# A change to a kernel

A Trainium2 kernel in Tile for eight cores. Each change is traced through the code before it is run; then its result is given, and at the end why.

## The inputs

From the reference program:

~~~python
kernel_name = 'mk_conv_attn_hybrid_d2_conv_nhwc256_r2_eed214'
~~~

The reference program's inputs, by name, type and shape, before any split over the cores:

~~~text
x: bfloat16 [4, 48, 48, 128]
L0_conv_sin: bfloat16 [48, 48, 16]
L0_conv_cos: bfloat16 [48, 48, 16]
L0_conv_mask: bfloat16 [8, 2304, 2304]
L0_conv_Wq: bfloat16 [128, 128]
L0_conv_bq: bfloat16 [128]
L0_conv_Wk: bfloat16 [128, 128]
L0_conv_bk: bfloat16 [128]
L0_conv_Wv: bfloat16 [128, 128]
L0_conv_bv: bfloat16 [128]
L0_conv_dw_w: bfloat16 [5, 5, 1, 128]
L0_conv_dw_b: bfloat16 [128]
L0_conv_Wo: bfloat16 [128, 128]
L0_conv_bo: bfloat16 [128]
L1_attn_Wq: bfloat16 [128, 128]
L1_attn_bq: bfloat16 [128]
L1_attn_Wk: bfloat16 [128, 128]
L1_attn_bk: bfloat16 [128]
L1_attn_Wv: bfloat16 [128, 128]
L1_attn_bv: bfloat16 [128]
L1_ffn_Wr: bfloat16 [128, 8]
L1_ffn_br: bfloat16 [8]
L1_ffn_W1: bfloat16 [8, 128, 256]
L1_ffn_b1: bfloat16 [8, 256]
L1_ffn_W2: bfloat16 [8, 256, 128]
L1_ffn_b2: bfloat16 [8, 128]
L1_ffn_gamma: bfloat16 [128]
L1_ffn_beta: bfloat16 [128]
~~~

## The kernel

This version passes the check below. Parts that the changes do not touch are left out, as marked.

~~~python
import concourse.bass as bass
import concourse.tile as tile
from concourse import mybir
from concourse.masks import make_identity
DT = mybir.dt
BF = DT.bfloat16
F32 = DT.float32
AF = mybir.ActivationFunctionType
ALU = mybir.AluOpType
AX = mybir.AxisListType
GROUPS = [list(range(8))]
NT = 2304
HS = 31
RT = 62
NTL = 38
# ... lines 16 to 22 stand in the diff
        "L0_conv_mask": (ax, None, None),
        "L0_conv_Wq": (None, ax),
        "L0_conv_Wk": (None, ax),
        "L0_conv_bq": (ax,),
        "L0_conv_bk": (ax,),
        "L0_conv_Wv": (None, ax),
        "L0_conv_bv": (ax,),
        "L0_conv_dw_w": (None, None, None, ax),
        "L0_conv_dw_b": (ax,),
    }
def kernel(tc, ins, outs):
    nc = tc.nc
    pid = nc.partition_id()
    half = pid % 2
    bo = pid // 2
    x = ins["x"]
    xf = x[:, :, :, :].rearrange("b h w c -> (b h w) c")
    outf = outs[0][:, :, :, :].rearrange("b h w c -> (b h w) c")
    const = tc.sbuf_pool(name="const", bufs=1)
    cp = const.__enter__()
    dram = tc.tile_pool(name="dram", bufs=1, space=bass.MemoryType.DRAM)
    dp = dram.__enter__()
    def cct(shape, dtype, name):
        return cp.tile(shape, dtype, name=name)
    ident = cct([128, 128], BF, "ident")
    make_identity(nc, ident[:])
    identf = cct([128, 128], F32, "identf")
    nc.gpsimd.tensor_copy(identf[:], ident[:])
    ones = cct([128, 128], BF, "ones")
    nc.gpsimd.memset(ones[:], 1.0)
    onesf = cct([128, 128], F32, "onesf")
    nc.gpsimd.memset(onesf[:], 1.0)
    eps5 = cct([128, 1], F32, "eps5")
    nc.gpsimd.memset(eps5[:], 1e-5)
    id4 = cct([128, 4, 128], BF, "id4")
    nc.gpsimd.tensor_copy(id4[:], ident[:].unsqueeze(1).to_broadcast([128, 4, 128]))
    mhalf = cct([128, 18], F32, "mhalf")
    nc.gpsimd.memset(mhalf[:], -0.5)
    Osb = cct([128, NPAD], BF, "osb")
# ... lines 62 to 69 stand in the diff
    xoO = cct([128, 9, 128], BF, "xoO")
    LPoO = cct([128, 9, 128], BF, "LPoO")
    wo = cct([128, 128], BF, "wo")
    bor = cct([1, 3, 128], BF, "bor")
    bvr = cct([1, 3, 128], BF, "bvr")
    wqk = cct([128, 3, 128], BF, "wqk")
    brw = cct([1, 4, 128], BF, "brw")
    wT = cct([128, 2, 128], BF, "wT")
    wTd = cct([128, 128], F32, "wTd")
    wT0 = cct([128, 1], F32, "wT0")
    gneg = cct([128, 1], F32, "gneg")
    G = cct([128, 128], BF, "G")
    bqf = cct([128, 1], F32, "bqf")
    gcol = cct([128, 1], F32, "gcol")
    vgb = cct([128, 3, 128], F32, "vgb")
    W1 = cct([128, 8, 256], BF, "W1")
    W2 = cct([128, 8, 2, 128], BF, "W2")
    b1r = cct([16, 128], BF, "b1r")
    b1 = cct([128, 8, 2], F32, "b1")
    b2r = cct([1, 8, 128], BF, "b2r")
    wrb = cct([128, 8], BF, "wrb")
    wr = cct([128, 8], F32, "wr")
    brb = cct([1, 8], BF, "brb")
    br = cct([1, 8], F32, "br")
# ... lines 94 to 100 stand in the diff
    Q = [lc.tile([128, 2, 2, 32], BF, name=f"q{j}") for j in range(NQ)]
    VA = lc.tile([128, 18, 4, 32], BF, name="va")
    C = lc.tile([128, NT], BF, name="c")
    QXN = (15, NTL - 15)
    QX1 = [lc.tile([128, 2, RT * n], BF, name=f"qx{j}") for j, n in enumerate(QXN)]
    dm = lc.tile([128, 2, 32], BF, name="dm")
    mask = ins["L0_conv_mask"]
    def load_kp(t):
        for h in range(2):
            m0 = t * RT + HS * h
            r = min(HS, NT - m0)
            if r > 0:
                nc.sync.dma_start(out=KP[t % NKP][64 * h + 33:64 * h + 33 + r], in_=mask[0, m0:m0 + r, :].unsqueeze(1).to_broadcast([r, 2, NT]))
    pro = tc.sbuf_pool(name="pro", bufs=1)
    pp = pro.__enter__()
    with tc.sbuf_pool(name="pro2", bufs=2) as pp2, tc.psum_pool(name="props", bufs=1) as ps:
        xt = [pp2.tile([128, 18, 128], BF, name=f"xt{b}", bufs=1) for b in range(4)]
        sc2 = pp2.tile([128, 2, 18, 16], BF, name="sc2", bufs=1)
        wsm = pp.tile([128, 2, 16], BF, name="wsm")
        brow = pp.tile([1, 4, 16], BF, name="brow")
        wvh = pp.tile([128, 16], BF, name="wvh")
        dww = pp.tile([25, 16], BF, name="dww")
        def load_x(b, eng):
            eng.dma_start(out=xt[b][:], in_=xf[b * NT:(b + 1) * NT, :].rearrange("(p i) c -> p i c", i=18))
        load_x(0, nc.sync)
        load_x(1, nc.scalar)
        load_x(2, nc.sync)
        for k, nm in enumerate(("L0_conv_cos", "L0_conv_sin")):
            nc.sync.dma_start(out=sc2[:, k], in_=ins[nm][:, :, :].rearrange("h w d -> (h w) d").rearrange("(p i) d -> p i d", i=18))
        load_x(3, nc.scalar)
        nc.scalar.dma_start(out=wsm[:, 0, :], in_=ins["L0_conv_Wq"][:, :])
        nc.scalar.dma_start(out=wsm[:, 1, :], in_=ins["L0_conv_Wk"][:, :])
        for k, nm in enumerate(("L0_conv_bq", "L0_conv_bk", "L0_conv_bv", "L0_conv_dw_b")):
            nc.sync.dma_start(out=brow[:, k, :], in_=ins[nm][:].unsqueeze(0))
        nc.scalar.dma_start(out=wvh[:], in_=ins["L0_conv_Wv"][:, :])
        nc.scalar.dma_start(out=dww[:], in_=ins["L0_conv_dw_w"][:, :, :, :].rearrange("a b o c -> (a b o) c"))
        WB = pp.tile([128, 2, 2, 2, 2, 16], BF, name="WB")
        fl = pp.tile([128, 2, 512], BF, name="fl")
        nc.vector.memset(fl[:, 0], -1.0)
        nc.vector.memset(fl[:, 1], 1.0)
# ... lines 141 to 146 stand in the diff
            nc.vector.memset(QX1[1][64 * h:64 * h + 32, :, NT - HS - RT * QXN[0]:], 0.0)
        gm = pp.tile([128, 128], F32, name="gm")
        nc.gpsimd.memset(gm[:], 0.25)
        gmv = gm[:].rearrange("p (g f) -> p g f", f=4)
        nc.gpsimd.affine_select(out=gmv, in_=gmv, compare_op=ALU.is_ge, fill=0.0, base=0,
                                pattern=[[-4, 32], [0, 4]], channel_multiplier=1)
        nc.gpsimd.affine_select(out=gmv, in_=gmv, compare_op=ALU.is_ge, fill=0.0, base=3,
                                pattern=[[4, 32], [0, 4]], channel_multiplier=-1)
        nc.gpsimd.memset(VA[:], 0.0)
        nc.gpsimd.memset(VA[:, :, :, 16:17], 1.0)
        WVP = pp.tile([128, 4, 2, 4, 16], BF, name="WVP")
        nc.gpsimd.memset(WVP[:], 0.0)
        VP = pp.tile([128, 53, 52], BF, name="VP")
        nc.gpsimd.memset(VP[:], 0.0)
        for b in range(4):
            nc.gpsimd.tensor_copy(WVP[:, b, :, b, :], wvh[:].unsqueeze(1).to_broadcast([128, 2, 16]))
        dw8 = pp.tile([25, 8, 16], BF, name="dw8")
        nc.gpsimd.tensor_copy(dw8[:], dww[:].unsqueeze(1).to_broadcast([25, 8, 16]))
        wr4 = pp.tile([128, 2, 2, 16], BF, name="wr4")
        BR = pp.tile([1, 4, 8, 16], BF, name="BR")
        br4 = pp.tile([1, 2, 2, 16], BF, name="br4")
        def rot4(dst, src, eng):
            for s, f in ((0, 1.0), (1, 0.25)):
                eng.tensor_scalar_mul(dst[:, 0, s, :], src[:, s, :], f)
                d2 = dst[:, 1, s, :].rearrange("p (i two) -> p i two", two=2)
                s2 = src[:, s, :].rearrange("p (i two) -> p i two", two=2)
                eng.tensor_scalar_mul(d2[:, :, 0], s2[:, :, 1], -f)
                eng.tensor_scalar_mul(d2[:, :, 1], s2[:, :, 0], f)
        mv = pp.tile([128, 4, 2], F32, name="mv")
        xT = [pp.tile([128, 128, 18], BF, name=f"xT{b}") for b in range(4)]
        xn = [xT[b][:].rearrange("c p i -> c (p i)") for b in range(4)]
        CS = [pp2.tile([128, 128, 18], BF, name=f"CS{k}", bufs=1) for k in range(2)]
        def batch_in(b):
            st = pp2.tile([128, 6, 6], F32, name="st")
            for g in range(3):
                tp = ps.tile([128, 6, 128], BF, name="tp", tag="tp", bufs=4)
                for i in range(6):
                    nc.tensor.transpose(tp[:, i, :], xt[b][:, g * 6 + i, :], ident[:])
                for s in range(2):
                    nc.vector.bn_stats(st[:, g * 2 + s, :], tp[:, s * 3:(s + 1) * 3, :].rearrange("c i p -> c (i p)"))
                nc.scalar.copy(xT[b][:, :, g * 6:(g + 1) * 6], tp[:].rearrange("c i p -> c p i"))
            nc.vector.bn_aggr(mv[:, b, :], st[:].rearrange("p a b -> p (a b)"))
        def tables(k):
            sc8 = pp2.tile([128, 18, 8, 16], BF, name="sc8", bufs=1)
            nc.vector.tensor_copy(sc8[:], sc2[:, k].unsqueeze(2).to_broadcast([128, 18, 8, 16]))
            for g in range(3):
                tp = ps.tile([128, 6, 128], BF, name="tp", tag="tp", bufs=4)
# ... lines 194 to 249 stand in the diff
                    for j in js:
                        nc.sync.dma_start(out=KP[j][64 * h:64 * h + 32, p, a:b], in_=C[64 + 32 * p:96 + 32 * p, a:b])
        def spread_q(j):
            a = RT * QXN[0] * j
# ... lines 254 to 260 stand in the diff
            ab = []
            for r in range(2):
                pj = ps.tile([128, 512], F32, name=f"pj{r}", tag=f"pj{r}")
                for e in range(2):
                    for s in range(2):
# ... lines 266 to 273 stand in the diff
                spread_q(0)
# ... lines 275 to 281 stand in the diff
        dwT = pp.tile([128, 3, 5], F32, name="dwT")
        wpv = wps[:, 0:25].rearrange("p (a b) -> p a b", b=5)
        nc.gpsimd.memset(dwT[:, 2, :], 0.0)
        for j in range(3):
            nc.vector.tensor_copy(dwT[0:64, j, :], wpv[0:64, 2 * j])
            if j < 2:
                nc.vector.tensor_copy(dwT[64:128, j, :], wpv[64:128, 2 * j + 1])
        DG = pp.tile([128, 3, 5, 64], BF, name="DG")
        id2 = pp.tile([128, 64], BF, name="id2")
        nc.gpsimd.tensor_copy(id2[0:64], ident[0:64, 0:64])
        nc.gpsimd.tensor_copy(id2[64:128], ident[64:128, 64:128])
        for j in range(3):
            for kx in range(5):
                nc.scalar.mul(DG[:, j, kx, :], id2[:], dwT[:, j, kx:kx + 1])
        LPs = pp.tile([128, 1152], BF, name="LPs")
    def load_weights():
        nc.gpsimd.dma_start(out=wo[:], in_=ins["L0_conv_Wo"][:, :])
        nc.gpsimd.dma_start(out=bor[:], in_=ins["L0_conv_bo"][:].unsqueeze(0).unsqueeze(0).to_broadcast([1, 3, 128]))
        nc.gpsimd.dma_start(out=bvr[:], in_=ins["L1_attn_bv"][:].unsqueeze(0).unsqueeze(0).to_broadcast([1, 3, 128]))
        for k, nm in enumerate(("L1_attn_Wq", "L1_attn_Wk", "L1_attn_Wv")):
            nc.gpsimd.dma_start(out=wqk[:, k, :], in_=ins[nm][:, :])
        for k, nm in enumerate(("L1_attn_bq", "L1_attn_bv", "L1_ffn_gamma", "L1_ffn_beta")):
            nc.gpsimd.dma_start(out=brw[:, k, :], in_=ins[nm][:].unsqueeze(0))
# ... lines 305 to 307 left out
        nc.gpsimd.dma_start(out=b2r[:], in_=ins["L1_ffn_b2"][:, :].unsqueeze(0))
        nc.gpsimd.dma_start(out=wrb[:], in_=ins["L1_ffn_Wr"][:, :])
        nc.gpsimd.dma_start(out=brb[:], in_=ins["L1_ffn_br"][:].unsqueeze(0))
        nc.gpsimd.dma_start(out=xo[:], in_=xf[bass.ds(bo * NT, NT), :].rearrange("(i p) c -> p i c", p=128))
        nc.gpsimd.dma_start(out=xoO[:], in_=xf[bass.ds(pid * 1152, 1152), :].rearrange("(p i) c -> p i c", i=9))
    def vproj_tok(pool, b):
        pv = pool.tile([128, 18, 16], F32, name="pvv", tag="aux")
        for i in range(18):
            nc.tensor.matmul(pv[:, i, :], lhsT=xn[b][:, i * 128:(i + 1) * 128], rhs=wvh[:], start=True, stop=True)
        nc.scalar.copy(VA[:, :, b, 0:16], pv[:])
    def lepe_items(pool):
        out = []
        for c in range(6):
            def vproj(c=c):
                pj = pool.tile([128, 8, 48], F32, name="lv", tag="aux")
                for b in range(4):
                    nc.tensor.matmul(pj[:].rearrange("p a b -> p (a b)"), lhsT=WVP[:, b].rearrange("p a b d -> p (a b d)"),
                                     rhs=xn[b][:, c * 384:(c + 1) * 384], start=b == 0, stop=b == 3)
                nc.scalar.activation(VP[0:64, 2 + c * 8:10 + c * 8, 2:50], pj[0:64], AF.Identity, bias=bcol[0:64, 2:3])
                nc.scalar.activation(VP[64:128, 1 + c * 8:9 + c * 8, 2:50], pj[64:128], AF.Identity, bias=bcol[64:128, 2:3])
            out.append(vproj)
        for q in range(12):
            def conv(q=q):
                pj = pool.tile([128, 2, 48], F32, name="lc", tag="aux")
                for k in range(15):
                    j, kx = divmod(k, 5)
                    for c in range(2):
                        y0 = 24 * c + 2 * q + 2 * j
                        nc.tensor.matmul(pj[64 * c:64 * c + 64], lhsT=DG[:, j, kx, :], rhs=VP[:, y0:y0 + 2, kx:kx + 48], start=k == 0, stop=k == 14)
                nc.scalar.activation(LPs[:, q * 96:(q + 1) * 96], pj[:].rearrange("p a b -> p (a b)"), AF.Identity, bias=bcol[:, 4:5])
            out.append(conv)
        def send():
            for c in range(2):
                for b in range(4):
                    nc.sync.dma_start(out=sendP[2 * b:2 * b + 2, :, c * 1152:(c + 1) * 1152].rearrange("s d n -> d s n"),
                                      in_=LPs[64 * c + 16 * b:64 * c + 16 * b + 16, :].unsqueeze(1).to_broadcast([16, 2, 1152]))
# ... lines 344 to 348 left out
        def p_wt():
            tp = pool.tile([128, 2, 128], BF, name="tpw", tag="aux")
            for k in range(2):
                nc.tensor.transpose(tp[:, k, :], wqk[:, k, :], ident[:])
# ... lines 353 to 358 left out
        def p_g():
            gp = pool.tile([128, 132], F32, name="gp", tag="aux")
            nc.tensor.matmul(gp[:, 0:128], lhsT=wT[:, 0, :], rhs=wT[:, 1, :], start=True, stop=True)
            nc.tensor.matmul(gp[:, 128:129], lhsT=brw[:, 0, :], rhs=ones[0:1, 0:1], start=True, stop=True)
            nc.scalar.mul(gneg[:], gp[:, 0:1], -1.0)
            nc.scalar.activation(G[:], gp[:, 0:128], AF.Identity, bias=gneg[:])
            nc.scalar.copy(bqf[:], gp[:, 128:129])
        def p_b():
            bp = pool.tile([128, 4, 128], F32, name="bp", tag="aux")
            nc.tensor.matmul(bp[:, 3, 0:1], lhsT=wTd[:], rhs=bqf[:], start=True, stop=True)
            for k in range(3):
                nc.tensor.matmul(bp[:, k, :], lhsT=ones[0:1, :], rhs=brw[:, k + 1, :], start=True, stop=True)
            nc.scalar.copy(vgb[:], bp[:, 0:3])
            nc.scalar.copy(gcol[:], bp[:, 3, 0:1])
        def p_b1():
            bp = pool.tile([128, 16], BF, name="b1p", tag="aux")
            nc.tensor.transpose(bp[:], b1r[:], ident[0:16, 0:16])
            nc.scalar.copy(b1[:].rearrange("p a b -> p (a b)"), bp[:])
        out += [p_wt, p_g, p_b, p_b1]
        return out
# ... lines 379 to 396 stand in the diff
            k += cc.remote_dma_broadcast_einops(LTp[j][:], sendL[j][:], remote_sem=recv, rearrange="R S n -> S R n")
            cc.wait_inc(recv, k, acquire=[OTp[j][:], LTp[j][:]])
    with tc.sbuf_pool(name="pt", bufs=2) as ptp, tc.sbuf_pool(name="mxp", bufs=4) as mp, \
            tc.psum_pool(name="s1", bufs=2) as s1p, tc.psum_pool(name="stp", bufs=3) as stp, \
            tc.psum_pool(name="auxp", bufs=1) as auxp:
        MX, MR, P_, PV_ = {}, {}, {}, {}
        def nset(t):
            return 2 if t * RT + HS < NT else 1
        def build_q(t):
            qj = 0 if t < QXN[0] else 1
            o = (t - QXN[0] * qj) * RT
            nc.gpsimd.tensor_mul(Q[t % NQ][:], QX1[qj][:, :, o:o + 32].unsqueeze(2).to_broadcast([128, 2, 2, 32]),
                                 dm[:].unsqueeze(1).to_broadcast([128, 2, 2, 32]))
        def s1_item(t, c):
            w = 512 if c < 4 else 256
            ns = nset(t)
# ... lines 413 to 415 left out
            for h in range(ns):
                for p in range(2):
                    nc.tensor.matmul(a[64 * p:64 * p + 64, h, 0:w], lhsT=Q[t % NQ][64 * h:64 * h + 64, p].rearrange("k b n -> k (b n)"),
                                     rhs=KP[t % NKP][64 * h:64 * h + 64, p, c * 512:c * 512 + w], start=True, stop=True)
            nc.vector.reduce_max(MX[t][:, 0:ns, c], a[:, 0:ns, 0:w], axis=AX.X)
            if c == 4:
                MR[t] = mp.tile([128, 2], BF, name="m2")
                nc.vector.reduce_max(MR[t][:, 0:ns], MX[t][:, 0:ns], axis=AX.X)
        def tr_item(t):
            ns = nset(t)
            tr = auxp.tile([2, 4, 128], F32, name="tr", tag="aux")
# ... lines 427 to 431 left out
        def st_item(t, k):
# ... lines 433 to 437 left out
            for j in range(nm):
                i = 4 * k + j
                for p in range(2):
                    for h in range(ns):
                        nc.tensor.matmul(aa[h][:, j, 2 * p:2 * p + 2], lhsT=KP[t % NKP][64 * h:64 * h + 64, p, i * 128:(i + 1) * 128],
                                         rhs=Q[t % NQ][64 * h:64 * h + 64, p], start=True, stop=True)
            for h in range(ns):
                nc.scalar.activation(P_[t][:, h, 4 * k:4 * k + nm], aa[h][:, 0:nm], AF.Exp)
            if k == 4 and t + NKP < NTL:
                load_kp(t + NKP)
        def pv_item(t, part):
            ns = nset(t)
            if part == 0:
                PV_[t] = auxp.tile([128, 2, 32], F32, name="pv", tag="aux")
            pv = PV_[t]
            for i in range(9 * part, 9 * part + 9):
                for b in range(4):
                    nc.tensor.matmul(pv[32 * b:32 * b + 32, 0:ns], lhsT=VA[:, i, b, :], rhs=P_[t][:, 0:ns, i, b, :], start=i == 0, stop=i == 17)
            if part == 1:
                nc.scalar.copy(Osb[:, t * RT:t * RT + HS * ns].rearrange("p (s n) -> p s n", s=ns), pv[:, 0:ns, 0:HS])
                if t in PIECE_AT:
                    exchange(PIECE_AT[t])
        PIECE_AT = {-(-n1 // RT) - 1: j for j, (n0, n1) in enumerate(PIECES)}
        LAG = 2
# ... lines 462 to 464 left out
        lep = lepe_items(auxp)
        with tc.manual_schedule(engines={mybir.EngineType.PE}):
            for t in range(NTL + LAG + 1):
                if t == 0:
                    nc.scalar.copy(KP[2][:], KP[0][:])
                    load_kp(2)
                if t == 1:
                    nc.gpsimd.tensor_copy(KP[3][:], KP[0][:])
                    load_kp(3)
                    spread_q(1)
                if t == 3:
                    load_weights()
                if t + AHEAD < NTL:
                    build_q(t + AHEAD)
                for c in range(5):
                    if t < NTL:
# ... lines 481 to 494 stand in the diff
    lp_ = late.__enter__()
    def ct(shape, dtype, name):
        return lp_.tile(shape, dtype, name=name)
    tnT = ct([128, NT], BF, "tnT")
    VB = ct([128, 18, 130], BF, "VB")
    QP = ct([128, 1152], BF, "QP")
    T2o = ct([128, 9, 128], F32, "T2o")
    negrow = ct([1, 512], BF, "negrow")
    nc.gpsimd.memset(negrow[:], -1.0)
    nc.gpsimd.memset(VB[:, :, 128:129], 1.0)
    def ln_rows(pool, src, i0, n, mvv, rr, nm, name, root=False):
        for i in range(i0, i0 + n):
            stt = pool.tile([128, 6], F32, name=name + "st", tag=name + "st", bufs=4)
            nc.vector.bn_stats(stt[:], src(i))
            nc.vector.bn_aggr(mvv[:, i, :], stt[:])
        sl = slice(i0, i0 + n)
        if root:
            nc.scalar.activation(rr[:, sl], mvv[:, sl, 1], AF.Sqrt, bias=eps5[:])
            nc.vector.reciprocal(rr[:, sl], rr[:, sl])
        else:
            nc.vector.tensor_scalar_add(rr[:, sl], mvv[:, sl, 1], 1e-5)
            nc.gpsimd.tensor_tensor(rr[:, sl], rr[:, sl], mhalf[:, sl], ALU.pow)
        if nm is None:
            return
        nc.vector.scalar_tensor_tensor(nm[:, sl], mvv[:, sl, 0], -1.0, rr[:, sl], ALU.mult, ALU.mult)
    AT = ct([128, NT], BF, "AT")
    ATo = ct([128, 9, 128], BF, "ATo")
    with tc.sbuf_pool(name="p2", bufs=1) as pp, tc.psum_pool(name="p2t", bufs=5) as tps, tc.psum_pool(name="p2m", bufs=3) as mmp:
        tn = pp.tile([128, 18, 128], BF, name="tn")
        R1 = pp.tile([8, 128], BF, name="R1")
        mvv = pp.tile([128, 18, 2], F32, name="mvv")
        rr = pp.tile([128, 18], F32, name="rr")
        nm = pp.tile([128, 18], F32, name="nm")
        tt = {}
        def prefill(g):
            tt[g] = tps.tile([128, 3, 128], F32, name="tt")
            nc.tensor.matmul(tt[g][:].rearrange("p a b -> p (a b)"), lhsT=ident[:], rhs=xo[:, g * 3:g * 3 + 3, :].rearrange("p a b -> p (a b)"), start=True, stop=False, skip_group_check=True)
            nc.tensor.matmul(tt[g][:].rearrange("p a b -> p (a b)"), lhsT=ones[0:1, :], rhs=bor[:].rearrange("o a b -> o (a b)"), start=False, stop=False, skip_group_check=True)
# ... lines 533 to 549 stand in the diff
            for k in range(k0, k0 + nk):
                nc.tensor.matmul(tile_of(k), lhsT=AT[:, k * 128:(k + 1) * 128], rhs=wo[:], start=False, stop=True, skip_group_check=True)
        def stB(j, k0, nk):
            ln_rows(pp, tile_of, k0, nk, mvv, rr, nm, "l1", root=True)
        def stC(j, k0, nk):
            for k in range(k0, k0 + nk):
                if k % 3 == 1:
                    nc.vector.tensor_scalar(tn[:, k, :], tile_of(k), rr[:, k:k + 1], nm[:, k:k + 1], ALU.mult, ALU.add)
                else:
                    nc.scalar.activation(tn[:, k, :], tile_of(k), AF.Identity, bias=nm[:, k:k + 1], scale=rr[:, k:k + 1])
            tp = mmp.tile([128, 3, 128], BF, name="tp2", tag="mm")
            for i in range(nk):
                nc.tensor.transpose(tp[:, i, :], tn[:, k0 + i, :], ident[:])
            nc.scalar.copy(tnT[:, k0 * 128:(k0 + nk) * 128], tp[:, 0:nk].rearrange("p a b -> p (a b)"))
        def stD(j, k0, nk):
            vp = mmp.tile([128, 3, 128], F32, name="vp", tag="mm")
            for i in range(nk):
# ... lines 567 to 586 stand in the diff
    u = ct([128, 9, 128], F32, "u")
    ub = ct([128, 9, 128], BF, "ub")
    uT = ct([128, 1152], BF, "uT")
    ssum = ct([128, 1], F32, "ssum")
    sall = ct([128, 8, 1], F32, "sall")
    with tc.sbuf_pool(name="p3", bufs=2) as pp, tc.psum_pool(name="p3s1", bufs=3) as s1p, \
            tc.psum_pool(name="p3st", bufs=3) as stp, tc.psum_pool(name="p3pv", bufs=1) as pvp, tc.psum_pool(name="p3m", bufs=1) as mmp:
        mv2 = pp.tile([128, 9, 2], F32, name="mv2", bufs=1)
        rr2 = pp.tile([128, 9], F32, name="rr2", bufs=1)
        nm2 = pp.tile([128, 9], F32, name="nm2", bufs=1)
        M_, P3, PV3 = {}, {}, {}
        def max_items(g):
            out = []
            M_[g] = pp.tile([128, 3, 5], F32, name="m")
            m = M_[g]
            def big(j, c):
                a = s1p.tile([128, 512], F32, name="a", tag="a")
                nc.tensor.matmul(a[:], lhsT=QP[:, (g * 3 + j) * 128:(g * 3 + j + 1) * 128], rhs=tnT[:, c * 512:(c + 1) * 512], start=True, stop=True)
                nc.vector.reduce_max(m[:, j, c:c + 1], a[:], axis=AX.X)
            def rest(js):
                a = s1p.tile([128, 2, 256], F32, name="a", tag="a")
                for e, j in enumerate(js):
                    nc.tensor.matmul(a[:, e, :], lhsT=QP[:, (g * 3 + j) * 128:(g * 3 + j + 1) * 128], rhs=tnT[:, 2048:2304], start=True, stop=True)
                nc.vector.reduce_max(m[:, js[0]:js[-1] + 1, 4], a[:, 0:len(js), :], axis=AX.X)
# ... lines 611 to 616 left out
        def t2o_item(g):
            tp = mmp.tile([128, 3, 128], F32, name="to", tag="m")
            tpf = tp[:].rearrange("p a b -> p (a b)")
            nc.tensor.matmul(tpf, lhsT=ident[:], rhs=xoO[:, g * 3:g * 3 + 3, :].rearrange("p a b -> p (a b)"), start=True, stop=False, skip_group_check=True)
            nc.tensor.matmul(tpf, lhsT=ones[0:1, :], rhs=bor[:].rearrange("o a b -> o (a b)"), start=False, stop=False, skip_group_check=True)
            nc.tensor.matmul(tpf, lhsT=ones[0:1, :], rhs=bvr[:].rearrange("o a b -> o (a b)"), start=False, stop=False, skip_group_check=True)
# ... lines 623 to 627 left out
        def max_row(g):
            m2 = pp.tile([128, 3], BF, name="m2")
            nc.vector.reduce_max(m2[:], M_[g][:], axis=AX.X)
            mr = mmp.tile([1, 3, 128], F32, name="mr", tag="m")
            for j in range(3):
                nc.tensor.matmul(mr[:, j, :], lhsT=m2[:, j:j + 1], rhs=ident[:], start=True, stop=True)
            nc.scalar.copy(QP[0:1, g * 384:(g + 1) * 384], mr[:].rearrange("o a b -> o (a b)"))
        def st3(g, i):
# ... lines 636 to 638 left out
            nc.tensor.matmul(st[:], lhsT=tnT[:, i * 128:(i + 1) * 128], rhs=QP[:, g * 384:(g + 1) * 384], start=True, stop=True)
            nc.scalar.activation(P3[g][:, i, :], st[:], AF.Exp)
# ... lines 641 to 647 left out
        def fin3(g):
            pv = PV3[g]
            rl = pp.tile([128, 3, 1], F32, name="rl")
            nc.vector.reciprocal(rl[:], pv[:, :, 128:129])
            for j in range(3):
                k = g * 3 + j
                nc.vector.scalar_tensor_tensor(T2o[:, k, :], pv[:, j, 0:128], rl[:, j, :], T2o[:, k, :], ALU.mult, ALU.add)
            ln_rows(pp, lambda i: T2o[:, i, :], g * 3, 3, mv2, rr2, nm2, "l2")
            for k in range(g * 3, g * 3 + 3):
                nc.scalar.activation(ub[:, k, :], T2o[:, k, :], AF.Identity, bias=nm2[:, k:k + 1], scale=rr2[:, k:k + 1])
                nc.vector.tensor_scalar(u[:, k, :], T2o[:, k, :], rr2[:, k:k + 1], nm2[:, k:k + 1], ALU.mult, ALU.add)
        def tr3(g):
            tp = mmp.tile([128, 3, 128], BF, name="tp3", tag="m")
            for i in range(3):
                nc.tensor.transpose(tp[:, i, :], ub[:, g * 3 + i, :], ident[:])
            nc.vector.tensor_copy(uT[:, g * 384:(g + 1) * 384], tp[:].rearrange("p a b -> p (a b)"))
        with tc.manual_schedule(engines={mybir.EngineType.PE}):
# ... lines 665 to 684 left out
            for i in range(9):
                nc.tensor.matmul(sp[:], lhsT=ub[:, i, :], rhs=ones[:, 0:1], start=i == 0, stop=i == 8)
# ... lines 687 to 692 left out
    with tc.sbuf_pool(name="p4", bufs=1) as pp, tc.psum_pool(name="p4ps", bufs=2) as ps:
        nc.gpsimd.tensor_add(T2o[:], T2o[:], vgb[:, 2:3, :].to_broadcast([128, 9, 128]))
# ... lines 695 to 697 left out
        nc.vector.tensor_scalar_mul(m5[:, 0:4], m5[:, 0:4], 1.0 / NT)
        nc.vector.tensor_copy(m5[:, 4:5], m5[:, bass.ds(bo, 1)])
        lp = ps.tile([5, 8], F32, name="lp", tag="mm")
        nc.tensor.matmul(lp[:], lhsT=m5[:], rhs=wr[:], start=True, stop=False)
        nc.tensor.matmul(lp[:], lhsT=onesf[0:1, 0:5], rhs=br[:], start=False, stop=True)
        def softmax(src, np_, w, name, scale=None):
            mxx = pp.tile([np_, 1], F32, name=name + "m")
            nc.vector.tensor_reduce(mxx[:], src, op=ALU.max, axis=AX.X, negate=True)
            e = pp.tile([np_, w], F32, name=name + "e")
            s = pp.tile([np_, 1], F32, name=name + "s")
            nc.scalar.activation(e[:], src, AF.Exp, bias=mxx[:], accum_out=s[:])
            nc.vector.reciprocal(s[:], s[:])
# ... lines 710 to 713 left out
        nc.gpsimd.tensor_scalar(sel[:, 1:2], identf[0:5, 4:5], -float(NT), float(NT), ALU.mult, ALU.add)
        rw = softmax(lp[:], 5, 8, "sa")
        rp = ps.tile([1, 2, 8], F32, name="rp", tag="mm")
# ... lines 717 to 719 left out
        nc.vector.reciprocal(sc[:], rp[:, 1, :])
        nc.vector.tensor_scalar(sc[:], sc[:], 1440.0, 1.0, ALU.mult, ALU.min)
# ... lines 722 to 730 left out
        nc.scalar.activation(tw[:], mv8[:, 0:2], AF.Exp, bias=nmx[:], accum_out=tws[:])
# ... lines 732 to 745 left out
        nc.vector.reciprocal(tws[:], tws[:])
        nc.vector.tensor_scalar_mul(tw[:], tw[:], tws[:])
        wp = ps.tile([128, 2], F32, name="wp", tag="mm")
        nc.tensor.matmul(wp[:], lhsT=onesf[0:1, :], rhs=tw[:], start=True, stop=True)
        nc.vector.tensor_copy(twb[:], wp[:])
        for k, e in enumerate(es):
# ... lines 752 to 760 left out
        mine = [pp.tile([128, n, 128], BF, name=f"mine{g}") for g, (k0, n) in enumerate(CH)]
        every = [pp.tile([128, 8, n * 128], BF, name=f"every{g}") for g, (k0, n) in enumerate(CH)]
        def hidden(g):
            for f in range(4):
                hp = ps.tile([128, 384], F32, name="hp", tag="hp", bufs=4)
                nc.tensor.matmul(hp[:], lhsT=W1s[:, f // 2, (f % 2) * 128:(f % 2 + 1) * 128], rhs=uT[:, g * 384:(g + 1) * 384], start=True, stop=True)
                nc.scalar.activation(HT[:, f, g * 384:(g + 1) * 384], hp[:], AF.Gelu, bias=b1s[:, f // 2, f % 2:f % 2 + 1])
        YP = {}
        def second(g):
            YP[g] = ps.tile([128, 3, 128], F32, name="yp", tag="yp", bufs=2)
            for i in range(3):
# ... lines 772 to 774 left out
                nc.tensor.matmul(YP[g][:, i, :], lhsT=ones[0:1, :], rhs=b2s[:], start=False, stop=True)
        def norm(g):
            k0, n = CH[g]
            gs = slice(k0, k0 + n)
            nc.vector.tensor_add(R[:, gs, :], YP[g][:], u[:, gs, :])
            ln_rows(pp, lambda i: R[:, i, :], k0, n, mv3, rr3, None, "l3", root=True)
            for k in range(k0, k0 + n):
                nc.vector.scalar_tensor_tensor(Z[:, k, :], R[:, k, :], mv3[:, k, 0:1], vgb[:, 1, :], ALU.subtract, ALU.mult)
                nc.vector.scalar_tensor_tensor(mine[g][:, k - k0, :], Z[:, k, :], rr3[:, k:k + 1], T2o[:, k, :], ALU.mult, ALU.add)
        ov = outf.rearrange("(r p i) c -> p r (i c)", r=8, p=128)
        with tc.collective(replica_groups=GROUPS, shared_outs=[e[:] for e in every], sems=3) as cc:
# ... lines 786 to 788 left out
            with tc.manual_schedule(engines={mybir.EngineType.PE, mybir.EngineType.Activation}):
# ... lines 790 to 800 left out
        for g, (k0, n) in enumerate(CH):
# ... lines 802 to 805 left out
~~~

## The check

Each version is built for the chip and then run in the instruction-level simulator with its race detector on. The run must end, and the outputs must be finite and agree with the reference within bounds. A version can fail by a data race, a semaphore race, a deadlock, NaN or inf, wrong values, a read of memory that it has not written, or a refusal by the build. The simulator fills memory that was never written with NaN and refuses most reads of bytes that still belong to an earlier tile. Tile gives a tile its slot at its first write; tiles of one tag take their slots in the order in which the code first writes them, while other ready work may be reordered; a deadlock over slots is found when the kernel is built.

## Change 1, to the kernel above

~~~diff
--- before.py
+++ after.py
@@ -16,7 +16,8 @@
 NPAD = RT * NTL
 NKP = 4
 NQ = 8
-PIECES = [(0, 2176), (2176, 2304)]
+PIECES = [(0, 1664), (1664, 2176), (2176, 2304)]
+NP = len(PIECES)
 def input_shard_spec():
     ax = ("core_a", "core_b", "hbm")
     return {
@@ -62,8 +63,8 @@
     LPo = cct([128, NT], BF, "LPo")
     OTp = [cct([128, n1 - n0], BF, f"OT{j}") for j, (n0, n1) in enumerate(PIECES)]
     LTp = [cct([8, n1 - n0], BF, f"LT{j}") for j, (n0, n1) in enumerate(PIECES)]
-    Lr = cct([128, 136], BF, "Lr")
-    Rr = cct([128, 136], BF, "Rr")
+    Lr = [cct([128, (n1 - n0) // 16], BF, f"Lr{j}") for j, (n0, n1) in enumerate(PIECES[:-1])]
+    Rr = [cct([128, (n1 - n0) // 16], BF, f"Rr{j}") for j, (n0, n1) in enumerate(PIECES[:-1])]
     E8 = cct([8, 8, 16], BF, "E8")
     nc.gpsimd.tensor_copy(E8[:], ident[0:8, 0:8].unsqueeze(2).to_broadcast([8, 8, 16]))
     xo = cct([128, 18, 128], BF, "xo")
@@ -94,7 +95,7 @@
     sendP = dp.tile([8, 16, NT], BF, name="sendP")
     sendO = [dp.tile([8, 16, n1 - n0], BF, name=f"sendO{j}") for j, (n0, n1) in enumerate(PIECES)]
     sendL = [dp.tile([8, n1 - n0], BF, name=f"sendL{j}") for j, (n0, n1) in enumerate(PIECES)]
-    tmpL = dp.tile([8, PIECES[0][1]], BF, name="tmpL")
+    tmpL = [dp.tile([8, n1 - n0], BF, name=f"tmpL{j}") for j, (n0, n1) in enumerate(PIECES[:-1])]
     loopc = tc.sbuf_pool(name="loopc", bufs=1)
     lc = loopc.__enter__()
     KP = [lc.tile([128, 2, NT], BF, name=f"kp{j}") for j in range(NKP)]
@@ -141,6 +142,7 @@
         nc.vector.memset(WB[:], 0.0)
         nc.vector.tensor_copy(KP[0][:].rearrange("p a (b n) -> p (a b) n", n=256),
                               fl[:, 0:1, 0:256].to_broadcast([128, 18, 256]))
+        nc.vector.tensor_copy(KP[1][:, :, 1024:].rearrange("p a (b n) -> p a b n", n=256), fl[:, 0:1, 0:256].unsqueeze(1).to_broadcast([128, 2, 5, 256]))
         for j in range(2):
             nc.vector.tensor_copy(QX1[j][:].rearrange("p a (b n) -> p (a b) n", n=RT), fl[:, 1:2, 0:RT].to_broadcast([128, 2 * QXN[j], RT]))
         for h in range(2):
@@ -194,56 +196,57 @@
                 for i in range(6):
                     nc.tensor.transpose(tp[:, i, :], sc8[:, g * 6 + i].rearrange("p a d -> p (a d)"), ident[:])
                 nc.scalar.copy(CS[k][:, :, g * 6:(g + 1) * 6], tp[:].rearrange("c i p -> c p i"))
-        batch_in(0)
-        tables(0)
-        batch_in(1)
-        tables(1)
-        batch_in(2)
-        nc.gpsimd.memset(dm[:], 0.0)
-        dsum = pp.tile([128, 2], F32, name="dsum")
-        for h in range(2):
-            r = slice(64 * h, 64 * h + 32)
-            nc.vector.reduce_sum(dsum[r, :], ident[r, r].rearrange("p (b d) -> p b d", d=16), axis=AX.X)
-            nc.gpsimd.tensor_copy(dm[r, :, 0:HS], dsum[r, :].unsqueeze(2).to_broadcast([32, 2, HS]))
-            nc.gpsimd.tensor_copy(dm[64 * h + 32:64 * h + 64, :, 0:HS], ident[64 * h + 32:64 * h + 64, 64 * h + 33:64 * h + 64].unsqueeze(1).to_broadcast([32, 2, HS]))
-        rot4(wr4, wsm, nc.vector)
-        for b in range(2):
-            nc.vector.tensor_copy(WB[:, :, :, b, b, :], wr4[:])
-        rot4(br4, brow, nc.vector)
-        for r in range(2):
-            nc.vector.tensor_copy(BR[:, r].rearrange("p (s b) d -> p s b d", s=2), br4[:, r].unsqueeze(2).to_broadcast([1, 2, 4, 16]))
-        nc.vector.tensor_copy(BR[:, 2], brow[:, 2:3, :].to_broadcast([1, 8, 16]))
-        nc.vector.tensor_copy(BR[:, 3], brow[:, 3:4, :].to_broadcast([1, 8, 16]))
-        bps = ps.tile([128, 4], F32, name="bps", tag="small")
-        for k in range(4):
-            nc.tensor.matmul(bps[:, k:k + 1], lhsT=BR[:, k].rearrange("p a b -> p (a b)"), rhs=ones[0:1, 0:1], start=True, stop=True)
-        bcol = pp.tile([128, 5], F32, name="bcol")
-        nc.vector.tensor_copy(bcol[:, 0:4], bps[:])
-        nc.vector.tensor_add(bcol[:, 4:5], bcol[:, 2:3], bcol[:, 3:4])
-        batch_in(3)
-        me = pp.tile([128, 2, 4], F32, name="me")
-        nc.vector.tensor_mul(me[:, 1, :], mv[:, :, 0], mv[:, :, 0])
-        nc.vector.tensor_copy(me[:, 0, :], mv[:, :, 0])
-        nc.vector.tensor_add(me[:, 1, :], me[:, 1, :], mv[:, :, 1])
-        gps = ps.tile([128, 8], F32, name="gps", tag="small")
-        nc.tensor.matmul(gps[:], lhsT=gm[:], rhs=me[:].rearrange("p a b -> p (a b)"), start=True, stop=True)
-        ga = pp.tile([128, 2, 4], F32, name="ga")
-        nc.vector.tensor_copy(ga[:].rearrange("p a b -> p (a b)"), gps[:])
-        vr = pp.tile([128, 4], F32, name="vr")
-        nc.vector.tensor_mul(vr[:], ga[:, 0, :], ga[:, 0, :])
-        nc.vector.tensor_sub(vr[:], ga[:, 1, :], vr[:])
-        rs = pp.tile([128, 4], F32, name="rs")
-        nc.scalar.activation(rs[:], vr[:], AF.Sqrt, bias=eps5[:])
-        nc.vector.reciprocal(rs[:], rs[:])
-        nmr = pp.tile([128, 4], F32, name="nmr")
-        nc.vector.scalar_tensor_tensor(nmr[:], ga[:, 0, :], -1.0, rs[:], ALU.mult, ALU.mult)
-        for lo, hi in ((0, 768), (768, NT)):
-            for b in (3, 0, 1, 2):
-                xs = xn[b][:, lo:hi]
-                if b == 3:
-                    nc.scalar.activation(xs, xs, AF.Identity, bias=nmr[:, b:b + 1], scale=rs[:, b:b + 1])
-                else:
-                    nc.vector.tensor_scalar(xs, xs, rs[:, b:b + 1], nmr[:, b:b + 1], ALU.mult, ALU.add)
+        with tc.manual_schedule(engines={mybir.EngineType.PE, mybir.EngineType.DVE, mybir.EngineType.Activation}):
+            batch_in(0)
+            batch_in(1)
+            tables(0)
+            batch_in(2)
+            tables(1)
+            nc.gpsimd.memset(dm[:], 0.0)
+            dsum = pp.tile([128, 2], F32, name="dsum")
+            for h in range(2):
+                r = slice(64 * h, 64 * h + 32)
+                nc.vector.reduce_sum(dsum[r, :], ident[r, r].rearrange("p (b d) -> p b d", d=16), axis=AX.X)
+                nc.gpsimd.tensor_copy(dm[r, :, 0:HS], dsum[r, :].unsqueeze(2).to_broadcast([32, 2, HS]))
+                nc.gpsimd.tensor_copy(dm[64 * h + 32:64 * h + 64, :, 0:HS], ident[64 * h + 32:64 * h + 64, 64 * h + 33:64 * h + 64].unsqueeze(1).to_broadcast([32, 2, HS]))
+            rot4(wr4, wsm, nc.vector)
+            for b in range(2):
+                nc.vector.tensor_copy(WB[:, :, :, b, b, :], wr4[:])
+            rot4(br4, brow, nc.vector)
+            for r in range(2):
+                nc.vector.tensor_copy(BR[:, r].rearrange("p (s b) d -> p s b d", s=2), br4[:, r].unsqueeze(2).to_broadcast([1, 2, 4, 16]))
+            nc.vector.tensor_copy(BR[:, 2], brow[:, 2:3, :].to_broadcast([1, 8, 16]))
+            nc.vector.tensor_copy(BR[:, 3], brow[:, 3:4, :].to_broadcast([1, 8, 16]))
+            bps = ps.tile([128, 4], F32, name="bps", tag="small")
+            for k in range(4):
+                nc.tensor.matmul(bps[:, k:k + 1], lhsT=BR[:, k].rearrange("p a b -> p (a b)"), rhs=ones[0:1, 0:1], start=True, stop=True)
+            bcol = pp.tile([128, 5], F32, name="bcol")
+            nc.vector.tensor_copy(bcol[:, 0:4], bps[:])
+            nc.vector.tensor_add(bcol[:, 4:5], bcol[:, 2:3], bcol[:, 3:4])
+            batch_in(3)
+            me = pp.tile([128, 2, 4], F32, name="me")
+            nc.vector.tensor_mul(me[:, 1, :], mv[:, :, 0], mv[:, :, 0])
+            nc.vector.tensor_copy(me[:, 0, :], mv[:, :, 0])
+            nc.vector.tensor_add(me[:, 1, :], me[:, 1, :], mv[:, :, 1])
+            gps = ps.tile([128, 8], F32, name="gps", tag="small")
+            nc.tensor.matmul(gps[:], lhsT=gm[:], rhs=me[:].rearrange("p a b -> p (a b)"), start=True, stop=True)
+            ga = pp.tile([128, 2, 4], F32, name="ga")
+            nc.vector.tensor_copy(ga[:].rearrange("p a b -> p (a b)"), gps[:])
+            vr = pp.tile([128, 4], F32, name="vr")
+            nc.vector.tensor_mul(vr[:], ga[:, 0, :], ga[:, 0, :])
+            nc.vector.tensor_sub(vr[:], ga[:, 1, :], vr[:])
+            rs = pp.tile([128, 4], F32, name="rs")
+            nc.scalar.activation(rs[:], vr[:], AF.Sqrt, bias=eps5[:])
+            nc.vector.reciprocal(rs[:], rs[:])
+            nmr = pp.tile([128, 4], F32, name="nmr")
+            nc.vector.scalar_tensor_tensor(nmr[:], ga[:, 0, :], -1.0, rs[:], ALU.mult, ALU.mult)
+            for lo, hi in ((0, 768), (768, NT)):
+                for b in (3, 0, 1, 2):
+                    xs = xn[b][:, lo:hi]
+                    if b == 3:
+                        nc.scalar.activation(xs, xs, AF.Identity, bias=nmr[:, b:b + 1], scale=rs[:, b:b + 1])
+                    else:
+                        nc.vector.tensor_scalar(xs, xs, rs[:, b:b + 1], nmr[:, b:b + 1], ALU.mult, ALU.add)
         def spread(a, b, js):
             for h in range(2):
                 for p in range(2):
@@ -254,7 +257,7 @@
             for h in range(2):
                 e = min(a + RT * QXN[j], NT - HS * h)
                 for p in range(2):
-                    nc.gpsimd.dma_start(out=QX1[j][64 * h:64 * h + 32, p, 0:e - a], in_=C[32 * p:32 * p + 32, a + HS * h:e + HS * h])
+                    (nc.scalar if j == 0 else nc.gpsimd).dma_start(out=QX1[j][64 * h:64 * h + 32, p, 0:e - a], in_=C[32 * p:32 * p + 32, a + HS * h:e + HS * h])
         load_kp(0)
         chunks = [(c * 512, min(512, NT - c * 512)) for c in range(5)]
         for c0, cw in chunks:
@@ -266,8 +269,13 @@
                         for p in range(2):
                             nc.tensor.matmul(pj[64 * s + 32 * p:64 * s + 32 * p + 32, 0:cw], lhsT=WB[:, r, s, e].rearrange("p b d -> p (b d)"),
                                              rhs=xn[2 * p + e][:, c0:c0 + cw], start=e == 0, stop=e == 1)
-                t = pp2.tile([128, 512], F32, name=f"ab{r}", bufs=3)
-                nc.vector.scalar_tensor_tensor(t[:, 0:cw], pj[:, 0:cw], bcol[:, r:r + 1], CS[r][:].rearrange("c p i -> c (p i)")[:, c0:c0 + cw], ALU.add, ALU.mult)
+                t = pp2.tile([128, 512], F32, name=f"ab{r}", bufs=2)
+                cs = CS[r][:].rearrange("c p i -> c (p i)")[:, c0:c0 + cw]
+                if r == 0 or c0 == 2048:
+                    nc.vector.scalar_tensor_tensor(t[:, 0:cw], pj[:, 0:cw], bcol[:, r:r + 1], cs, ALU.add, ALU.mult)
+                else:
+                    nc.scalar.activation(t[:, 0:cw], pj[:, 0:cw], AF.Identity, bias=bcol[:, r:r + 1])
+                    nc.gpsimd.tensor_mul(t[:, 0:cw], t[:, 0:cw], cs)
                 ab.append(t)
             nc.vector.tensor_add(C[:, c0:c0 + cw], ab[0][:, 0:cw], ab[1][:, 0:cw])
             if c0 == 512:
@@ -275,7 +283,7 @@
                 spread(0, 1024, [0])
         spread(1024, NT, [0])
         nc.vector.tensor_copy(KP[1][:, :, 0:1024], KP[0][:, :, 0:1024])
-        nc.gpsimd.tensor_copy(KP[1][:, :, 1024:], KP[0][:, :, 1024:])
+        spread(1024, NT, [1])
         load_kp(1)
         wps = ps.tile([128, 32], BF, name="wps", tag="small")
         nc.tensor.transpose(wps[:, 0:25], dw8[:].rearrange("p a d -> p (a d)"), ident[0:25, 0:25])
@@ -379,18 +387,18 @@
     def exchange(j):
         n0, n1 = PIECES[j]
         n = n1 - n0
-        lsrc = Osb[16:128:32, n0:n1]
-        ldst = (tmpL if j == 0 else sendL[j])[:].rearrange("(b s) n -> b s n", s=2)
-        nc.gpsimd.dma_start(out=ldst, in_=lsrc.unsqueeze(1).to_broadcast([4, 2, n]))
-        if j == 0:
-            nc.gpsimd.dma_start(out=Lr[:], in_=tmpL[:].rearrange("b (a f) -> (b a) f", a=16))
+        last = j == NP - 1
+        ldst = (sendL[j] if last else tmpL[j])[:].rearrange("(b s) n -> b s n", s=2)
+        nc.gpsimd.dma_start(out=ldst, in_=Osb[16:128:32, n0:n1].unsqueeze(1).to_broadcast([4, 2, n]))
+        if not last:
+            nc.gpsimd.dma_start(out=Lr[j][:], in_=tmpL[j][:].rearrange("b (a f) -> (b a) f", a=16))
         for b in range(4):
             nc.gpsimd.dma_start(out=sendO[j][2 * b:2 * b + 2].rearrange("s d n -> d s n"),
-                              in_=Osb[32 * b:32 * b + 16, n0:n1].unsqueeze(1).to_broadcast([16, 2, n]))
-        if j == 0:
+                                in_=Osb[32 * b:32 * b + 16, n0:n1].unsqueeze(1).to_broadcast([16, 2, n]))
+        if not last:
             with nc.allow_low_precision("bf16 softmax scale"):
-                nc.vector.reciprocal(Rr[:], Lr[:])
-            nc.gpsimd.dma_start(out=sendL[j][:].rearrange("b (a f) -> (b a) f", a=16), in_=Rr[:])
+                nc.vector.reciprocal(Rr[j][:], Lr[j][:])
+            nc.gpsimd.dma_start(out=sendL[j][:].rearrange("b (a f) -> (b a) f", a=16), in_=Rr[j][:])
         with tc.collective(replica_groups=GROUPS, shared_outs=[OTp[j][:], LTp[j][:]], sems=1) as cc:
             (recv,) = cc.sems
             k = cc.remote_dma_broadcast_einops(OTp[j][:], sendO[j][:], remote_sem=recv, rearrange="R S c n -> S (R c) n")
@@ -481,14 +489,17 @@
                         s1_item(t, c)
                     if LAG <= t < NTL + LAG:
                         st_item(t - LAG, c)
-                    if t == 0 and c < 4:
-                        vproj_tok(auxp, c)
+                    if t in (1, 2) and c in (3, 4):
+                        vproj_tok(auxp, 2 * (t - 1) + c - 3)
                     if c == 0 and t >= 3 and lep:
                         lep.pop(0)()
                     if c == 1 and 1 <= t <= NTL:
                         tr_item(t - 1)
-                    if c in (2, 3) and t >= LAG + 1:
-                        pv_item(t - LAG - 1, c - 2)
+                    cv = (2, 3) if t < NTL else (0, 0)
+                    if t >= LAG + 1:
+                        for part in range(2):
+                            if cv[part] == c:
+                                pv_item(t - LAG - 1, part)
     pro.__exit__(None, None, None)
     loopc.__exit__(None, None, None)
     late = tc.sbuf_pool(name="late", bufs=1)
@@ -533,17 +544,17 @@
             for i in range(3):
                 k = g * 3 + i
                 nc.tensor.matmul(tt[g][:, i, :], lhsT=LPo[:, k * 128:(k + 1) * 128], rhs=wo[:], start=False, stop=False, skip_group_check=True)
-        segs = [(0, 0, 3), (0, 3, 3), (0, 6, 3), (0, 9, 3), (0, 12, 3), (0, 15, 2), (1, 17, 1)]
+        segs = [(0, 0, 3), (0, 3, 3), (0, 6, 3), (0, 9, 3), (0, 12, 1), (1, 13, 2), (1, 15, 2), (2, 17, 1)]
         def tile_of(k):
             return tt[k // 3][:, k % 3, :]
         def stA(j, k0, nk):
             n0 = PIECES[j][0]
             lo, hi = k0 * 128, (k0 + nk) * 128
             w = hi - lo
-            if j == 1:
+            if j == NP - 1:
                 with nc.allow_low_precision("bf16 softmax scale"):
-                    nc.vector.reciprocal(R1[:], LTp[1][:])
-            rsrc = LTp[0][:, lo:hi] if j == 0 else R1[:]
+                    nc.vector.reciprocal(R1[:], LTp[j][:])
+            rsrc = LTp[j][:, lo - n0:hi - n0] if j < NP - 1 else R1[:]
             bc = mmp.tile([128, 384], F32, name="bc", tag="mm")
             nc.tensor.matmul(bc[:, 0:w], lhsT=E8[:].rearrange("p a b -> p (a b)"), rhs=rsrc, start=True, stop=True)
             nc.vector.tensor_tensor(AT[:, lo:hi], OTp[j][:, lo - n0:hi - n0], bc[:, 0:w], ALU.mult)
@@ -567,20 +578,23 @@
                 k = k0 + i
                 nc.tensor.matmul(vp[:, i, :], lhsT=tnT[:, k * 128:(k + 1) * 128], rhs=wqk[:, 2, :], start=True, stop=True)
             nc.scalar.copy(VB[:, k0:k0 + nk, 0:128], vp[:, 0:nk])
-        for g in range(5):
-            prefill(g)
-        for step in range(len(segs) + 3):
-            if step == 4:
-                prefill(5)
-            for d, f in ((0, stA), (1, stB), (2, stC), (3, stD)):
-                if 0 <= step - d < len(segs):
-                    f(*segs[step - d])
+        with tc.manual_schedule(engines={mybir.EngineType.PE, mybir.EngineType.DVE, mybir.EngineType.Activation}):
+            for g in range(5):
+                prefill(g)
+            for step in range(len(segs) + 3):
+                if step == 5:
+                    prefill(5)
+                for d, f in ((3, stD), (2, stC), (0, stA), (1, stB)):
+                    if 0 <= step - d < len(segs):
+                        f(*segs[step - d])
         tnO = pp.tile([128, 9, 128], BF, name="tnO")
         nc.vector.tensor_copy(tnO[:], tnT[:, bass.ds(half * 1152, 1152)].rearrange("c (p i) -> c i p", i=9))
         for g in range(3):
             qp_ = mmp.tile([128, 384], F32, name="qp", tag="mm")
             nc.tensor.matmul(qp_[:], lhsT=G[:], rhs=tnO[:, g * 3:(g + 1) * 3, :].rearrange("c a b -> c (a b)"), start=True, stop=True)
             nc.scalar.activation(QP[:, g * 384:(g + 1) * 384], qp_[:], AF.Identity, bias=gcol[:])
+        wexp = pp.tile([1, 1], F32, name="wexp")
+        nc.scalar.activation(wexp[:], QP[0:1, 0:1], AF.Exp)
         nc.gpsimd.tensor_copy(tnT[0:1, 0:2048].rearrange("o (a n) -> o a n", n=512), negrow[:].unsqueeze(1).to_broadcast([1, 4, 512]))
         nc.gpsimd.tensor_copy(tnT[0:1, 2048:2304], negrow[:, 0:256])
     nc.gpsimd.tensor_copy(ATo[:], AT[:, bass.ds(half * 1152, 1152)].rearrange("c (p i) -> c i p", i=9))
~~~

### Trace

1. Hunks in order.
 a. `PIECES` becomes three pieces of 1664, 512 and 128 columns; `NP` is 3.
 b. `Lr`, `Rr`, `tmpL` become lists over the first two pieces.
 c. A new DVE fill of `KP[1][:, :, 1024:]`.
 d. The prologue goes under a manual order for PE, DVE and Activation; `tables(0)` moves after `batch_in(1)`, and `tables(1)` after `batch_in(2)`.
 e. `spread_q(0)` issues from scalar instead of gpsimd.
 f. `ab` has 2 buffers; for r = 1 ScalarE adds the bias and GpSimd multiplies.
 g. `spread(1024, NT, [1])` replaces a GpSimd copy.
 h. `exchange` handles three pieces.
 i. `vproj_tok` moves to t = 1, 2; in the tail both `pv_item` parts run at c = 0.
 j. `segs`, `stA`, the step order and the place of `prefill(5)` change, under a manual order.
 k. `wexp` is a new 1x1 Exp.

2. Pieces. 1664/16 = 104 and 512/16 = 32, so `Lr0` is [128, 104] and `Lr1` [128, 32]. `tmpL[0]` [8, 1664] seen as `(b a) f` with a = 16 is [128, 104]; `tmpL[1]` gives [128, 32]. The shapes agree. Per partition the two `Lr` tiles hold 208 + 64 = 272 bytes, the old size. `OTp` and `LTp` keep their total of 2304 columns.

3. When does each exchange fire? `-(-n1 // RT) - 1` gives 27 - 1 = 26 for 1664, 36 - 1 = 35 for 2176 and 38 - 1 = 37 for 2304. The keys are distinct. Is `Osb` filled far enough? Tile 26 ends at 27 × 62 = 1674, past 1664; tile 35 ends at 2232, past 2176. Both are covered by copies traced before the call.

4. `exchange(0)`: Osb rows 16, 48, 80, 112 go to `tmpL[0]`, then to `Lr[0]`, reciprocal into `Rr[0]`, then `sendL[0]`. Each link is a tile dependency. For j = 2 `last` holds, and `ldst` is `sendL[2]` directly, so no index past the two-element lists is used. `Rr[j]` is written under `allow_low_precision`. Each piece has its own `sendO`, `sendL`, `OTp`, `LTp`, and each collective its own `sems=1` with k counted from its own sends. Piece 0 now leaves in loop trip 29, while the loop still runs; every core reaches it in the same code order, so no core waits for a peer that waits for it. How sems are handed out between collectives is not printed.

5. `KP[1]`. `KP[1][:, :, 1024:]` is [128, 2, 1280] → [128, 2, 5, 256]; the source is [128, 1, 1, 256] broadcast to the same. Who supplies each row of the upper columns? Rows 64h..64h+31 come from the new spread, from `C[64+32p...]`. Row 64h+32 must be -1 and comes from the fill. Rows 64h+33..63 come from `load_kp(1)`: 33 + 31 = 64. Columns 0:1024 still come from `KP[0]`, row 32 included, and `load_kp(1)` then replaces its mask rows. All 64 rows of each half are written; the suspicion of a lost -1 row is answered by the fill. `KP[2]` and `KP[3]` still copy `KP[0]`, whose spread over 1024..2304 remains.

6. Does the prologue's manual order create a cycle? Slots to check: `tp` with 4 buffers, each written by PE and read by DVE and ScalarE in the same group; `st` with 2; `sc8` with 1, where `tables(1)` writes it after `tables(0)`'s transposes; `small` with 1, where `gps` follows the read of `bps` into `bcol`. In every case the releasing reader precedes the next writer in code, so each wait points backward. GpSimd's first `dm` copy of each h needs `dsum`, written just before. `mv` for all four batches is complete before `me`. `batch_in` and `tables` touch disjoint results, so the swapped order leaves values alone.

7. `spread_q(0)` on scalar: e = min(930, 2304 - 31h) = 930, so C is read up to column 961, after the chunk at 512 wrote to 1024. Both sides are bf16. The Trainium skill's DMA page ties casts to GpSimd; no cast occurs here, so a scalar-issued copy is legal.

8. The `ab` path: (pj + b) × cs is kept. ScalarE reads PSUM into SBUF tile `t`; GpSimd multiplies `t` by `cs`, both in SBUF. The Trainium skill's PSUM page bars GpSimd from PSUM, and no operand there is in PSUM. At c0 = 2048, cw = 256 and DVE does it. Two buffers per tag: chunk 2 needs chunk 0's slot, freed by chunk 0's `tensor_add`, which comes earlier.

9. `vproj_tok` gets b = 2(t-1)+c-3: t = 1 gives 0 and 1, t = 2 gives 2 and 3. The first `pv_item` is at t = 3, c = 2, after all four. The `aux` slot (1 buffer): `pv` is open between its two parts from t = 3 on only; at t = 1, 2 only `tr` at c = 1 is a neighbour, already finished. `xn` stays until `pro.__exit__` after the loop.

10. Tail: t = 38 runs `st_item(36, 0)`, then `pv_item(35, 0)` and `(35, 1)` at c = 0. Is P_[35] complete? `st_item(35, 0..4)` ran at t = 37. Then `tr_item(37)` at c = 1 takes `aux`, released by the Osb copy. Tile 37's `st_item` is at t = 39, after that `tr`; its pv is at t = 40, the last trip of 41. Each part matches exactly once: `cv[part] == c` with c = 0. The body of `tr_item` is left out in part; its call place did not move.

11. Phase 2. `segs` cover k 0..12, 13..16 and 17: 13 × 128 = 1664 and 17 × 128 = 2176, matching the pieces. For (1, 13, 2): lo - n0 = 0, hi - n0 = 256; for (1, 15, 2): 256..512. j = 2 uses `R1` [8, 128] with w = 128. No slice leaves its tile.

12. `tt` has 5 slots and 6 groups. `prefill(5)` at step 5 needs `tt[0]`, last read by `stC` of segment 0 at step 2. Group 5 is first used by segment 6 (k 15, 16) in `stA` at step 6. In time on both sides. Segment 4 (k = 12) and segment 5 (k = 13, 14) share `tt[4]`: PE adds column blocks 1, 2 at step 5 while k = 12 awaits statistics. Does that spoil it? The adds use `start=False` on other columns, so no bits are cleared, and same-bank accesses are serialized by Tile.

13. Step order stD, stC, stA, stB: each takes its segment's result from the previous step, so reordering inside a step changes nothing. `mm` has 3 slots; `vp`, `tp2`, `bc` are each read out within their own function. 5 + 3 banks = 8. `ln_rows` with `root=True` stays on DVE and ScalarE. No forward wait is found.

14. `wexp` reads `QP[0:1, 0:1]`, just written. `G` has column 0 subtracted, so that row is `gcol[0]` alone; Exp of it should be finite, and nothing reads `wexp`. The later `max_row` overwrite of QP follows it.

15. Weighing: every new index, slot and fill has closed. The riskiest new access is the upper part of `KP[1]`, closed by the new fill with `spread(1024, NT, [1])` and `load_kp(1)`. What remains open is the builder's handling of `EngineType.DVE` in a manual order and of an earlier collective, on which the lines show no fault. The forecast is a pass.

Verdict before the run: it passes the check (chance of passing: 83 in 100).

### Result

The version passed the check.

## Why change 1 passed

A near version read memory that it had not written, or went out of bounds:

~~~text
concourse.bass_interp.WorkerFailure: Worker process crashed during simulation: 1 (exit code 1), 2 (exit code 1), 3 (exit code 1), 4 (exit code 1), 5 (exit code 1), 6 (exit code 1), 7 (exit code 1), 8 (exit code 1)
Worker 1 raised RuntimeError: Attempt to read data for sbuf tensor kp1_175 (id: 52) accessed memory that's partially uninitialized
(The other workers' errors are in this exception's `raised`, and on stderr.)
~~~

From that version to this one:

~~~diff
--- before.py
+++ after.py
@@ -143,4 +143,5 @@
         nc.vector.tensor_copy(KP[0][:].rearrange("p a (b n) -> p (a b) n", n=256),
                               fl[:, 0:1, 0:256].to_broadcast([128, 18, 256]))
+        nc.vector.tensor_copy(KP[1][:, :, 1024:].rearrange("p a (b n) -> p a b n", n=256), fl[:, 0:1, 0:256].unsqueeze(1).to_broadcast([128, 2, 5, 256]))
         for j in range(2):
             nc.vector.tensor_copy(QX1[j][:].rearrange("p a (b n) -> p (a b) n", n=RT), fl[:, 1:2, 0:RT].to_broadcast([128, 2 * QXN[j], RT]))
~~~

The weakest place is rows 64h+32 (partitions 32 and 96) of `KP[1]`, columns 1024 to 2303. The kernel before the change filled them with `nc.gpsimd.tensor_copy(KP[1][:, :, 1024:], KP[0][:, :, 1024:])`, which carried over the -1.0 that `KP[0]` gets from `fl`. The change replaces that copy by `spread(1024, NT, [1])`, which writes only `KP[j][64 * h:64 * h + 32, p, a:b]`. `load_kp(1)` starts at `64 * h + 33` and writes 31 rows. So 32 + 31 of each 64 rows are covered, and one is left out.

The matmuls in `s1_item` and `st_item` read the whole of `64 * h:64 * h + 64`. In the near version the DVE fill of `KP[1][:, :, 1024:]` is absent, and it is the only line that differs. The message names `kp1_175` as "partially uninitialized", which fits exactly these two partitions. It does not name the reader; likely it is the `s1_item` matmul of tile 1 at c = 2, whose columns start at 1024.

With the fill, the two partitions hold -1.0, and the spread and the mask load replace the other rows later as tile dependencies. The rule, that every byte a plain matmul's operand covers must have been written, comes from the check and the message.

The trace in hindsight. The forecast was right. Step 5 decided it: it asked who supplies each row of the upper columns, gave row 64h+32 to the fill alone, and so named the line whose absence broke the near version. Recounted numbers include the 272 bytes of step 2, the firing tiles 26, 35 and 37, trip 29, and the segments of steps 11 and 12. One detail of step 6 is false, since the `tp` tiles in `tables` are read by ScalarE alone (DVE reads only those of `batch_in`), and this leaves its waits pointing backward all the same. Step 10 rested partly on the left-out body of `tr_item`, and step 4 left the hand-out of sems unseen. The pass settles, for the simulator, the doubts of step 15 about `EngineType.DVE` in a manual order and about the earlier collective. A chip was not run.

To carry over. When a whole-tile copy is replaced by partial writes, list the partitions each new write covers and compare them with the partitions the matmuls read; a constant row that only the copy carried needs a writer of its own.
